# A change to a kernel

A Trainium2 kernel in raw Bass. Each change is traced through the code before it is run; then its result is given, and at the end why.

## The inputs

From the reference program:

~~~python
kernel_name = 'mk_adaln_d1_jaxref_r4_392f64'
~~~

The reference program's inputs, by name, type and shape:

~~~text
L0_attn_x: float32 [8, 512, 256]
L0_attn_gamma_h: float32 [256]
L0_attn_wq_h: float32 [256, 512]
L0_attn_wkv_h: float32 [256, 1024]
L0_attn_wo_h: float32 [512, 256]
L0_attn_ln_g: float32 [256]
L0_attn_ln_b: float32 [256]
L0_attn_wqkv_l: float32 [256, 1536]
L0_attn_wo_l: float32 [512, 256]
L0_attn_rt_q: float32 [256]
L0_attn_rt_kv: float32 [256]
L0_ffn_W_fc: float32 [1024, 256]
L0_ffn_W_proj: float32 [256, 1024]
L0_c: float32 [8, 256]
L0_wmod: float32 [256, 1536]
~~~

## The kernel

This version passes the check below. Parts that the changes do not touch are left out, as marked.

~~~python
from contextlib import ExitStack
import numpy as np
import concourse.bass as bass
from concourse import mybir
F32 = mybir.dt.float32
F32R = mybir.dt.float32r
BF16 = mybir.dt.bfloat16
I32 = mybir.dt.int32
ALU = mybir.AluOpType
ACT = mybir.ActivationFunctionType
AX = mybir.AxisListType
P = 128
B, N, D = 8, 512, 256
H, DH = 8, 64
INNER = H * DH
W = 64
SEL = 256
F = 4 * D
STEPS = 5
T = N // P
KD = D // P
PAIRS = H // 2
NW = N // W
# ... lines 24 to 95 stand in the diff
    return [u for s in range(SLOTS) for u in slot_units(s, first, last)]
# ... lines 97 to 103 stand in the diff
    "tail": [("LX", 2), ("LX", 3), ("Z3", 0), ("Z3", 1), ("FC", 0), ("FC", 1), ("FC", 2), ("YA", 0),
             ("Z3", 2), ("Z3", 3)]
            + [u for i in range(3, 2 * FT) for u in (("FC", i), ("YA", i - 2))]
# ... lines 107 to 130 left out
    bank, before = i % BANKS, i // BANKS
# ... lines 132 to 140 left out
        half, f = divmod(i, FT)
        return f, slice(half * N // 2, (half + 1) * N // 2)
    return i, slice(0, N)
def norm_tokens(segment, i):
    half, k = divmod(i, KD)
    tiles = half_tiles(half if segment == "tail" else None)
# ... lines 147 to 163 stand in the diff
        def sb(name, shape, dt=F32):
            return ctx.enter_context(nc.sbuf_tensor(name, shape, dt))
        def sem(name):
            return ctx.enter_context(nc.semaphore(name))
# ... lines 168 to 204 left out
        tie = late[:, 1536:1792].bitcast(BF16).rearrange("p (t n) -> p t n", t=T)
        qT = sb("qT", [P, 2, N])
# ... lines 207 to 217 stand in the diff
            "p (t n) -> p t n", t=T)
        qT_r = qT[:, :, :].rearrange("p a (c n) -> p (a c) n", c=2)
        kT_r = kT[:, :, :].rearrange("p a (c n) -> p (a c) n", c=2)
        hoT = late[:, 0:1024].rearrange("p (t n) -> p t n", t=PAIRS)
# ... lines 222 to 224 left out
        lx = sb("lx", [P, T, D])
# ... lines 226 to 231 left out
        hid = sb("hid", [P, 3, N])
        hid_parts = [sb(f"hid_parts{i}", [P, 2, N], F32R) for i in range(2)]
        hid_relu = hid[:, 0:2, :]
# ... lines 235 to 257 stand in the diff
        drained = [sem(f"drained{i}") for i in range(BANKS)]
        consts_made = sem("consts_made")
        zeros_made = sem("zeros_made")
        zero_rows_stored = sem("zero_rows_stored")
# ... lines 262 to 269 left out
        wmlp_loaded = sem("wmlp_loaded")
# ... lines 271 to 277 left out
        low_made = sem("low_made")
        scores_ready = sem("scores_ready")
        min_ready = sem("min_ready")
        exp_ready = sem("exp_ready")
        inv_ready = sem("inv_ready")
        probs_ready = sem("probs_ready")
        pT_ready = sem("pT_ready")
# ... lines 285 to 290 stand in the diff
        mv3_ready = sem("mv3_ready")
# ... lines 292 to 333 left out
        def wait_drained(eng, segment, b, *units):
            last = {}
            for u in sorted(units, key=BANKED[segment].index):
                bank, before = bank_use(segment, b, u)
                last[bank] = before + 1
            for bank, count in last.items():
                eng.wait_ge(drained[bank], count)
# ... lines 341 to 375 left out
        def final(eng, n, half):
            sp2 = spikes[:, half, :].rearrange("p (t d) -> p t d", t=2)
            eng.wait_ge(gate_b_loaded, 16 * n + 16)
            eng.wait_ge(y_free, 2 * n + half + 3)
            eng.tensor_tensor(sp2, sp2, gate_b[:, :].unsqueeze(1).to_broadcast([P, 2, D]),
                              ALU.mult).then_inc(out_chain, 1)
            eng.wait_ge(out_chain, 2 * n + half + 1)
            eng.tensor_tensor(sp2, sp2, x2_rows(n)[:, 2 * half:2 * half + 2, :], ALU.add).then_inc(final_ready, 1)
# ... lines 384 to 387 left out
        def _(sp):
# ... lines 389 to 396 left out
            for i, a in enumerate((rt_q, rt_kv)):
                sp.dma_start(router[:, i, :], a.partition_broadcast(P)).then_inc(small_loaded, 16)
            load_wmod(slice(2 * D, 6 * D), wmod_rest_loaded)
# ... lines 400 to 413 stand in the diff
            sp.dma_start(raw_wkv[0], wkv_h[0:P, :]).then_inc(wr_loaded, 16)
# ... lines 415 to 443 left out
            def iteration(segment, b, first=False, last=False):
                if not last:
                    sp.wait_ge(xT_high, 2 * b + 2)
                    sp.dma_start(xa[:, :, :], batch(x, b + 1)).then_inc(x_loaded, 16)
# ... lines 448 to 454 stand in the diff
                    wait_drained(sp, segment, b, ("LO", 3))
# ... lines 456 to 458 left out
                else:
                    wait_drained(sp, segment, b, ("WP", 3))
                sp.dma_start(lx[:, :, :], batch(x, b)).then_inc(lx_loaded, 16)
# ... lines 462 to 479 left out
        def _(pool):
# ... lines 481 to 486 left out
                               pattern=[[-1, P]], channel_multiplier=1).then_inc(consts_made, 1)
# ... lines 488 to 494 stand in the diff
                ts = slice(tiles.start, tiles.stop)
                pool.tensor_scalar(veps[:, i, ts], mv[:, i, ts, 1], 1e-5, 1.0, ALU.add, ALU.mult).then_inc(chain, 1)
                pool.wait_ge(chain, count)
                return pool.tensor_tensor(rstd[:, i, ts], veps[:, i, ts], neg_half[:, ts], ALU.pow)
            def rstd1(n):
# ... lines 500 to 502 left out
            def rstd2(n):
# ... lines 504 to 514 left out
            def norm_rows(segment, n):
# ... lines 516 to 523 left out
            def scatter(segment, n, r, t):
                if t == 0:
                    wait_drained(pool, segment, n - 1, ("RK", r))
                    pool.wait_ge(hn_ready, n + 1)
                    if not (isinstance(n, int) and n == 0):
                        pool.wait_ge(sorted_loaded, 32 * n)
                    seal_waits(pool)
                pool.indirect_dma_start(out=sorted_rows[r], out_offset=bass.IndirectOffsetOnAxis(
                    ap=rank[:, r, t:t + 1], axis=0), in_=hn[:, t, :], in_offset=None).then_inc(scattered, 16)
# ... lines 533 to 551 left out
            def rstd3(n, half=None):
                count = n + 1 + (half or 0)
                pool.wait_ge(mv3_ready, count)
                seal_waits(pool)
                rstd_of(2, pool_chain3, count, half_tiles(half)).then_inc(rstd3_ready, 1)
# ... lines 557 to 561 left out
            def add_x(segment, b, u):
                kind, t = u
                n = light_batch(segment, b, u)
                rows = lg_last[:, t, :] if kind == "LX" else lg[:, t % 2, :]
                pool.wait_ge(lx_loaded, 16 * n + 16)
                wait_drained(pool, segment, b, u)
                pool.tensor_tensor(lx[:, t, :], lx[:, t, :], rows, ALU.add).then_inc(lx_ready, 1)
            def unit(segment, b, u):
                kind, i = u
                if kind == "FC":
                    if segment != "tail" or i % 2 == 0:
                        square_low(pool, segment, b, i)
                elif kind == "ZT":
                    low_part(segment, b, i)
                elif kind in ("LO", "LX"):
                    add_x(segment, b, u)
            def iteration(segment, b, first=False, last=False):
# ... lines 579 to 613 stand in the diff
                for t in range(T):
                    scatter("start", 0, r, t)
# ... lines 616 to 628 left out
        def _(act):
# ... lines 630 to 647 left out
            def unit(segment, b, u):
# ... lines 649 to 687 left out
                elif kind == "HT":
                    ps, _ = drain(segment, b, u)
                    for k in range(KD):
                        ins = act.activation(hT[0][:, i, k, :], ps[:, k * SEL:(k + 1) * SEL], ACT.Identity,
                                             scale=gamma_cols[:, 1, k:k + 1])
                    ins.then_inc(hT_high, 1)
                elif kind == "FC":
# ... lines 695 to 700 left out
                    _, cols = chunk_tokens(segment, i)
                    act.activation(hid_relu[:, i % 2, cols], ps[:, cols], ACT.Relu).then_inc(free, 1)
# ... lines 703 to 707 left out
            def routed_weights(k):
                act.wait_ge(wr_loaded, 48)
                act.activation(wq_r[0][:, k, :], raw_wq[:, k, :], ACT.Copy).then_inc(high_made, 1)
                act.activation(wkv_r[0][:, k, :], raw_wkv[k], ACT.Copy).then_inc(high_made, 1)
            def exp_step(n, s):
# ... lines 713 to 748 stand in the diff
                        exp_step(n + 2, slot_at(s + 2, last))
                    for u in slot_units(s, first, last):
# ... lines 751 to 766 left out
        def _(pe):
# ... lines 768 to 779 left out
            def unit(segment, b, u):
# ... lines 781 to 806 left out
                elif kind in ("HQ", "HK"):
                    r = 0 if kind == "HQ" else 1
                    if i == 0:
                        pe.wait_ge(hT_high, 2 * b + 1 + r)
                        if bank_use(segment, b, u)[0] != bank_use(segment, b, ("HT", r))[0]:
                            wait_drained(pe, segment, b, ("HT", r))
# ... lines 813 to 817 left out
                elif kind == "HV":
                    ins = split_product(ps[:, :], lambda p, k, cc: hT[p][:, 1, k, cc], slice(i * P, i * P + P),
# ... lines 820 to 826 stand in the diff
                elif kind in ("HO", "HX"):
                    pe.wait_ge(oT_copied, SLOTS * b if kind == "HO" else SLOTS * b + LAST_ORDER.index(SLOTS - 1) + 1)
# ... lines 829 to 835 left out
                elif kind == "Z3":
                    k, tiles, _ = norm_tokens(segment, i)
# ... lines 838 to 862 left out
                elif kind == "FC":
# ... lines 864 to 869 left out
                    f, cols = chunk_tokens(segment, i)
# ... lines 871 to 887 left out
            def scores(segment, b, n, s):
                if n > 0:
# ... lines 890 to 909 stand in the diff
                        wait_drained(pe, segment, b, ("HQ", p // 2), ("HK", p // 2))
                    for h, c in ((0, 0), (1, 1), (1, 0), (0, 1)):
                        query = j * P + c * W
# ... lines 913 to 915 left out
                ins.then_inc(scores_ready, 1)
            def turn(n, s):
                pe.wait_ge(probs_ready, n + 1)
                if n > 0:
# ... lines 920 to 962 stand in the diff
                for s in range(SLOTS):
                    n = SLOTS * b + s
# ... lines 965 to 971 left out
                if not last:
                    wait_drained(pe, segment, b, *PROJECTED_AHEAD)
# ... lines 974 to 998 left out
            for u in SEGMENTS["start"]:
                if u == ("NQ", 0):
                    pe.wait_ge(low_made, KD)
# ... lines 1002 to 1005 left out
            wait_drained(pe, "start", -1, *PROJECTED_AHEAD)
            iteration("first", 0, first=True)
# ... lines 1008 to 1018 stand in the diff
                bank, before = bank_use(segment, b, unit)
                dve.wait_ge(filled[bank], before + 1)
                return ps_unit[bank], drained[bank]
            def stats1(n, tiles=range(T)):
# ... lines 1023 to 1034 left out
            def center(n, tiles=range(T)):
                if n == 0:
                    wait_drained(dve, "setup", 0, ("MB", 0))
                elif tiles.start == 0:
                    dve.wait_ge(mod_a_loaded, 16 * n)
                dve.wait_ge(mv1_ready, n + 1)
                for t in tiles:
                    ins = dve.scalar_tensor_tensor(out=xa[:, t, :], in0=xa[:, t, :], scalar=mv[:, 0, t, 0:1],
                                                   in1=mod_a[:, 0, :], op0=ALU.subtract, op1=ALU.mult)
                if tiles.stop == T:
                    ins.then_inc(ln_chain, 1)
# ... lines 1046 to 1062 left out
            def router_scores(n, r):
                if isinstance(n, int) and n == 0 and r == 0:
                    dve.wait_ge(small_loaded, 80)
                if r == 1:
                    dve.wait_ge(score_ready, 2 * n + 1)
                for t in range(T):
                    ins = dve.tensor_tensor_reduce(products[:, t, :], h1[:, t, :], router[:, r, :], 1.0, 0.0,
                                                   ALU.mult, ALU.add, score[:, r, t:t + 1])
                ins.then_inc(score_ready, 1)
# ... lines 1072 to 1131 left out
            def third_norm(n, half=None):
                count = n + 1 + (half or 0)
                dve.wait_ge(mv3_ready, count)
                dve.wait_ge(rstd3_ready, count)
                for t in half_tiles(half):
                    ins = dve.tensor_scalar(gathered[:, t, :], x2_rows(n)[:, t, :], mv[:, 2, t, 0:1], rstd[:, 2, t:t + 1],
                                            ALU.subtract, ALU.mult)
                ins.then_inc(z3_ready, 1)
            def neuron(b, half, step, chunks=FT):
# ... lines 1141 to 1149 left out
                dve.wait_ge(lif_chain, done + step - 1)
                dve.scalar_tensor_tensor(out=spk, in0=yh, scalar=THRESHOLDS[step - 1], in1=spk, op0=ALU.is_gt,
# ... lines 1152 to 1174 stand in the diff
                if kind in ("WF", "WP"):
                    ps, free = drain(segment, b, u)
                    dve.wait_ge(high_made, WF_HIGH + FIRST_WEIGHTS.index(u) + 1)
                    dve.tensor_tensor(mlp_weight(1, u), ps[:, :], mlp_weight(0, u).bitcast(F32),
                                      ALU.subtract).then_inc(free, 1)
                elif kind in ("V", "NV", "HV"):
# ... lines 1181 to 1183 left out
                    dve.tensor_copy(v_r[:, i, :] if kind == "HV" else v[:, i, :], ps[:, :]).then_inc(free, 1)
# ... lines 1185 to 1197 left out
                elif kind in ("LO", "LX"):
# ... lines 1199 to 1203 left out
                    rows = lg_last[:, i, :] if kind == "LX" else lg[:, i % 2, :]
# ... lines 1205 to 1212 left out
            def routed_weights(k):
                dve.wait_ge(high_made, KD + 1 + 2 * k)
                dve.tensor_tensor(wq_r[1][:, k, :], raw_wq[:, k, :], wq_r[0][:, k, :].bitcast(F32),
                                  ALU.subtract).then_inc(low_made, 1)
# ... lines 1217 to 1279 stand in the diff
                ins.then_inc(setup_chain, 1)
                dve.wait_ge(setup_chain, step[0])
# ... lines 1282 to 1300 left out
            cols = ps[:, 0:4 * B].rearrange("p (q b) -> p q b", q=4)
# ... lines 1302 to 1304 left out
            for k in range(KD):
                dve.wait_ge(high_made, k + 1)
                dve.tensor_tensor(wqkv[1][:, k, :], raw_wqkv[k], wqkv[0][:, k, :].bitcast(F32),
                                  ALU.subtract).then_inc(low_made, 1)
# ... lines 1309 to 1311 left out
            dve.tensor_scalar(mod_norm[:, 0:D], ps[0:B, D:2 * D], 1.0, None, ALU.add).then_inc(free, 1)
# ... lines 1313 to 1316 left out
            high_part("start", -1, ("ZT", 0))
            high_part("start", -1, ("ZT", 1))
# ... lines 1319 to 1324 stand in the diff
            dve.tensor_scalar(mod_gate[:, D:2 * D], mod_gate[:, D:2 * D], 1.0 / STEPS, None,
                              ALU.mult).then_inc(mod_ready, 1)
            dve.tensor_scalar(gamma_cols[:, 1, :], gamma_cols[:, 0, :], float(D) ** 0.5, None,
                              ALU.mult).then_inc(low_made, 1)
# ... lines 1329 to 1340 left out
                iteration("loop", b)
# ... lines 1342 to 1351 stand in the diff
            for i in range(KD):
                high_part("tail", B, ("Z3", i))
# ... lines 1354 to 1384 left out
~~~

## The check

Each version is built for the chip and then run in the instruction-level simulator with its race detector on. The run must end, and the outputs must be finite and agree with the reference within bounds. A version can fail by a data race, a semaphore race, a deadlock, NaN or inf, wrong values, a read of memory that it has not written, or a refusal by the build. The simulator fills memory that was never written with NaN and refuses most reads of bytes that still belong to an earlier tile.

## Change 1, to the kernel above

~~~diff
--- before.py
+++ after.py
@@ -24,72 +24,63 @@
 FT = F // P
 WF_HIGH = 3 * KD
 LOW_PARTS = 3 * KD + 1
-LIGHT = PAIRS * T
+SPAN = 2
+LIGHT = PAIRS * T // SPAN
 HEAVY = PAIRS * (SEL // P)
 SLOTS = LIGHT + HEAVY
 SCALE = DH ** -0.5
 BANKS = 2
 SLOT_UNITS = {
-    0: [("HT", 0), ("K", 1), ("HT", 1)],
-    1: [("V", 3), ("HO", 0)],
-    2: [("HO", 1)],
-    3: [("Q", 2)],
-    4: [("K", 2), ("LO", 3)],
-    5: [("Q", 3)],
-    6: [("K", 3)],
-    7: [("HV", 1)],
-    8: [("HV", 0)],
-    9: [("Z3", 0), ("Z3", 1), ("HQ", 0)],
-    10: [("HK", 0), ("FC", 0)],
-    11: [("FC", 1), ("SR", 0)],
-    12: [("FC", 2), ("YA", 0)],
-    13: [("FC", 3), ("YA", 1)],
-    14: [("FC", 4), ("YA", 2), ("RK", 0), ("SR", 1)],
-    15: [("FC", 5), ("YA", 3)],
-    16: [("HQ", 1), ("FC", 6), ("YA", 4)],
-    17: [("HK", 1), ("FC", 7), ("YA", 5)],
-    18: [("YA", 6), ("ZT", 0), ("ZT", 1), ("RK", 1)],
-    19: [("YA", 7), ("NQ", 0)],
-    20: [("NK", 0), ("NV", 0)],
-    21: [("LO", 0), ("NV", 1)],
-    22: [("LO", 1), ("NQ", 1)],
-    23: [("LO", 2), ("NV", 2)],
+    0: [("HT", 0), ("Q", 2), ("HT", 1), "stats1a", ("K", 2), "stats1b"],
+    1: [("HO", 0), "center_a", ("V", 3), ("HO", 1), "center_b", ("LO", 3), "modulate"],
+    2: [("Q", 3), ("HV", 0), ("K", 3), ("HV", 1)],
+    3: [("HQ", 0), "add", "stats3a", ("HK", 0), "stats3b", "norm3"],
+    4: [("Z3", 0), ("Z3", 1), "stats2", ("FC", 0), "router0", ("FC", 1), "router1"],
+    5: [("SR", 0), ("FC", 2), ("YA", 0), ("FC", 3), "compare0a", "compare0b", ("YA", 1)],
+    6: [("FC", 4), ("YA", 2), ("RK", 0), ("SR", 1), ("FC", 5), "norm2", ("YA", 3)],
+    7: [("FC", 6), ("YA", 4), "compare1a", ("FC", 7), "compare1b"],
+    8: [("HQ", 1), ("YA", 5)],
+    9: [("HK", 1), ("YA", 6), ("RK", 1)],
+    10: [("ZT", 0), ("ZT", 1), ("YA", 7)],
+    11: [("NQ", 0), "y01", "y02", ("NK", 0), "y03"],
+    12: [("NV", 0), "y04", ("LO", 0), "y05", "y11"],
+    13: [("NQ", 1), "y12", ("LO", 1), "y13"],
+    14: [("NK", 1), "y14", ("LO", 2), "y15"],
+    15: [("NV", 1), ("NV", 2)],
 }
-LAST_ORDER = [*range(LIGHT // 2), *range(LIGHT, SLOTS)] + [p * T + m for m in range(T) for p in (2, 3)]
+LAST_ORDER = [*range(LIGHT // 2), *range(LIGHT, SLOTS)] + [p * T // SPAN + m for m in range(T // SPAN) for p in (2, 3)]
 LAST_UNITS = {
-    0: [("HT", 0), ("K", 1), ("HT", 1)],
-    1: [("V", 3), ("HO", 0), ("HO", 1)],
-    2: [("HQ", 0)],
-    3: [("HK", 0), ("LO", 3)],
-    4: [("HV", 1)],
-    5: [("HQ", 1)],
-    6: [("HK", 1)],
-    7: [("HV", 0)],
-    8: [("Z3", 0), ("Z3", 1)],
-    9: [("FC", 0), ("Q", 2)],
-    10: [("FC", 1), ("K", 2)],
-    11: [("FC", 2), ("YA", 0)],
-    12: [("FC", 3), ("YA", 1)],
-    13: [("Q", 3), ("FC", 4), ("YA", 2)],
-    14: [("K", 3)],
-    15: [("FC", 5), ("YA", 3)],
-    16: [("FC", 6), ("YA", 4)],
-    17: [("FC", 7), ("YA", 5)],
-    18: [("HX", 0), ("HX", 1)],
-    19: [("YA", 6), ("YA", 7)],
-    20: [("LX", 0)],
-    22: [("LX", 1)],
+    0: [("HT", 0), ("HQ", 0), ("HT", 1), ("HK", 0)],
+    1: [("HO", 0), ("V", 3), ("HO", 1), ("LO", 3)],
+    2: [("HV", 0), ("HV", 1), ("HQ", 1)],
+    3: [("HK", 1), "add", "stats3a", "stats3b", "norm3"],
+    4: [("Z3", 0), ("Z3", 1)],
+    5: [("FC", 0), ("Q", 2)],
+    6: [("FC", 1), ("K", 2)],
+    7: [("FC", 2), ("YA", 0)],
+    8: [("FC", 3), ("YA", 1)],
+    9: [("Q", 3), ("FC", 4), ("YA", 2)],
+    10: [("K", 3)],
+    11: [("FC", 5), ("YA", 3)],
+    12: [("FC", 6), ("YA", 4), ("FC", 7), ("YA", 5)],
+    13: [("HX", 0), ("HX", 1), ("YA", 6), ("YA", 7)],
+    14: ["y01", "y02", "y03", "y04", "y05"],
+    15: [("LX", 0), ("LX", 1), "y11", "y12", "y13", "y14", "y15"],
 }
-FIRST_UNITS = {8: [("WF", 0)], 9: [("WF", 1)], 10: [("WF", 2)], 11: [("WF", 3), ("WP", 0)], 12: [("WP", 1)],
-               13: [("WP", 2), ("WP", 3)]}
+TILE_HALVES = {"a": range(T // 2), "b": range(T // 2, T)}
+POOL_SLOTS = {"rstd1": 0, "gather": 1, "rstd3": 3, "rstd2": 4, "norm_rows": 4, "scatter0": 6, "scatter1": 10}
+LAST_POOL_SLOTS = {"gather": 1, "rstd3": 3, "tail_gather": 13}
+FIRST_UNITS = {4: [("WF", 0), ("WF", 1)], 5: [("WF", 2), ("WF", 3), ("WP", 0)], 6: [("WP", 1), ("WP", 2), ("WP", 3)]}
 FIRST_WEIGHTS = [u for units in FIRST_UNITS.values() for u in units]
 EARLIER_UNITS = [(k, i) for k in ("HO", "Z3", "FC", "YA") for i in range(FT)] + [("LO", T - 1)]
-PROJECTED_AHEAD = [("NQ", 1), ("NV", 0), ("NV", 1), ("NV", 2)]
-def slot_units(slot, first, last):
+PROJECTED_AHEAD = [("NQ", 1), ("NK", 1), ("NV", 0), ("NV", 1), ("NV", 2)]
+def slot_work(slot, first, last):
     if last:
         return LAST_UNITS.get(slot, [])
-    units = [u for u in SLOT_UNITS[slot] if not (first and u in EARLIER_UNITS)]
-    return units + FIRST_UNITS.get(slot, []) if first else units
+    work = [u for u in SLOT_UNITS[slot] if not (first and u in EARLIER_UNITS)]
+    return work + FIRST_UNITS.get(slot, []) if first else work
+def slot_units(slot, first, last):
+    return [u for u in slot_work(slot, first, last) if isinstance(u, tuple)]
 def slot_at(position, last):
     return LAST_ORDER[position] if last and 0 <= position < SLOTS else position % SLOTS
 def iteration_units(first, last):
@@ -97,7 +88,7 @@
 SEGMENTS = {
     "setup": [("SC", 0), ("MB", 0), ("MC", 0)] + [("MR", i) for i in range(3)],
     "start": [("ZT", 0), ("ZT", 1), ("SR", 0), ("NQ", 0), ("NK", 0), ("RK", 0), ("NV", 0), ("SR", 1), ("NV", 1),
-              ("NQ", 1), ("NV", 2), ("RK", 1)],
+              ("NQ", 1), ("NV", 2), ("RK", 1), ("NK", 1)],
     "first": iteration_units(True, False),
     "loop": iteration_units(False, False),
     "last": iteration_units(False, True),
@@ -147,17 +138,28 @@
     return k, tiles, slice(tiles.start * P, tiles.stop * P)
 def half_tiles(half):
     return range(T) if half is None else range(half * T // 2, (half + 1) * T // 2)
-def score_columns(s, part):
+def light_slot(s):
+    p, i = divmod(s, T // SPAN)
+    return p, i * SPAN
+def slot_parts(s):
+    return [(w, k) for w in range(2) for k in range(SPAN if s < LIGHT else 1)]
+def key_columns(s, w, k):
     if s >= LIGHT:
         return 0, SEL
-    m = s % T
-    return (W if m == 0 and part == 0 else 0), (2 * W if m == T - 1 and part == 1 else 3 * W)
-def probs_columns(s, part):
-    lo, hi = score_columns(s, part)
-    first = part * SEL if s >= LIGHT else (1 - part) * 3 * W
+    m = light_slot(s)[1] + k
+    return (W if m == 0 and w == 0 else 0), (2 * W if m == T - 1 and w == 1 else 3 * W)
+def score_columns(s, w, k):
+    lo, hi = key_columns(s, w, k)
+    return slice(k * 3 * W + lo, k * 3 * W + hi)
+def probs_columns(s, w, k):
+    lo, hi = key_columns(s, w, k)
+    first = w * SEL if s >= LIGHT else k * 6 * W + (1 - w) * 3 * W
     return slice(first + lo, first + hi)
 def probs_buffer(n):
-    return n % (T + 1)
+    return n % 3
+def spread_count(n):
+    b, position = divmod(n, SLOTS)
+    return LIGHT * b + sum(slot_at(i, b == B - 1) < LIGHT for i in range(position))
 def adaln_block_kernel(nc, x, gamma_h, wq_h, wkv_h, wo_h, ln_g, ln_b, wqkv_l, wo_l, rt_q, rt_kv,
                        w_fc, w_proj, c, wmod, out):
     with ExitStack() as ctx:
@@ -207,11 +209,11 @@
         kT = sb("kT", [P, 2, N])
         v = sb("v", [P, T, INNER])
         v_r = sb("v_r", [P, SEL // P, INNER])
-        probs = sb("probs", [P, T + 1, 2 * SEL])
-        probsT = sb("probsT", [P, 512])
-        row_min = sb("row_min", [P, 3, 2])
-        row_sum = sb("row_sum", [P, 3, 2])
-        row_inv = sb("row_inv", [P, 3, 2])
+        probs = sb("probs", [P, 3, SPAN * 6 * W])
+        probsT = sb("probsT", [P, SPAN * 6 * W])
+        row_min = sb("row_min", [P, 3, 2, SPAN])
+        row_sum = sb("row_sum", [P, 3, 2, SPAN])
+        row_inv = sb("row_inv", [P, 3, 2, SPAN])
         loT = sb("loT", [P, PAIRS, N])
         routed = sb("routed", [P, 2, 2, D])
         products = routed[:, 0, :, :].rearrange("p t d -> p (t d)").bitcast(BF16).rearrange(
@@ -235,23 +237,21 @@
         lg = hid[:, 0, :].rearrange("p (a d) -> p a d", a=2)
         hid_square = hid[:, 2, :]
         spikes = sb("spikes", [P, 2, 2 * D])
-        membrane = sb("membrane", [P, 2, 2 * D])
         raw_wmod = [loT[:, 0:3, :].rearrange("p t n -> p (t n)"), late[:, 0:1536]]
         raw_wqkv = [hid[:, :, :].rearrange("p t n -> p (t n)"),
-                    probs[:, 0:3, :].rearrange("p a n -> p (a n)")]
+                    probs[:, 0:2, :].rearrange("p a n -> p (a n)")]
         raw_wq = loT[:, 2:4, :]
         raw_wkv = [hid[:, 0:2, :].rearrange("p t n -> p (t n)"), v_r[:, :, :].rearrange("p t n -> p (t n)")]
         raw_wfc = [x2[:, :, :], spikes[:, :, :].rearrange("p a n -> p (a n)").rearrange("p (t d) -> p t d", t=T)]
-        raw_wproj = [membrane[:, :, :].rearrange("p a n -> p (a n)"), lx[:, :, :].rearrange("p a n -> p (a n)")]
+        raw_wproj = [hid[:, 0:2, :].rearrange("p t n -> p (t n)"), lx[:, :, :].rearrange("p a n -> p (a n)")]
         silu = hn[0:B, 0:3, :]
         siluT = sb("siluT", [P, KD, B])
         silu_first = h1[:, 0, :].rearrange("p (k n) -> p k n", k=KD)
         mod_norm, mod_gate, gates, gates_abs = (v[0:B, i, :] for i in range(4))
-        gates_sign = probsT[0:B, :]
+        gates_sign = probsT[0:B, 0:2 * D]
         ps_scores = ctx.enter_context(nc.psum_tensor("ps_scores", [P, 2, 512], F32))
         ps_turned = ctx.enter_context(nc.psum_tensor("ps_turned", [P, 2, 512], F32))
-        ps_pT = ps_turned[:, :, 0:SEL]
-        ps_oT = ps_turned[:, :, SEL:SEL + P]
+        ps_oT = [t[:, :, 6 * W:6 * W + P] for t in (ps_turned, ps_scores)]
         ps_y = [ctx.enter_context(nc.psum_tensor(f"ps_y{i}", [P, 512], F32)) for i in range(2)]
         ps_unit = [ctx.enter_context(nc.psum_tensor(f"ps_unit{i}", [P, 512], F32)) for i in range(BANKS)]
         filled = [sem(f"filled{i}") for i in range(BANKS)]
@@ -285,6 +285,7 @@
         pT_copied = sem("pT_copied")
         oT_ready = sem("oT_ready")
         oT_copied = sem("oT_copied")
+        spread_copied = sem("spread_copied")
         ln_chain = sem("ln_chain")
         mv1_ready = sem("mv1_ready")
         mv2_ready = sem("mv2_ready")
@@ -400,14 +401,14 @@
             sp.dma_start(raw_wkv[1], wkv_h[P:2 * P, :]).then_inc(wr_loaded, 16)
             sp.wait_ge(zeros_made, 1)
             sp.dma_start(routed_out[0:SEL, :].rearrange("(p r) d -> p (r d)", p=P),
-                         probs[:, T, :]).then_inc(zero_rows_stored, 16)
+                         probsT[:, 0:2 * D]).then_inc(zero_rows_stored, 16)
             sp.dma_start(wo_light[:, :, :], wo_l.rearrange("(t p) n -> p t n", p=P)).then_inc(wo_loaded, 16)
             sp.dma_start(wo_heavy[:, :, :], wo_h.rearrange("(t p) n -> p t n", p=P)).then_inc(wo_loaded, 16)
             for i in range(2):
                 sp.dma_start(raw_wfc[i],
                              w_fc[i * 512:(i + 1) * 512, :].rearrange("(t p) d -> p t d", p=P)
                              ).then_inc(wmlp_loaded, 16)
-                sp.dma_start(raw_wproj[i], w_proj[i * P:(i + 1) * P, :]).then_inc(wmlp_loaded, 16)
+            sp.dma_start(raw_wproj[1], w_proj[P:2 * P, :]).then_inc(wmlp_loaded, 16)
             wait_drained(sp, "setup", 0, ("MR", 2))
             sp.dma_start(raw_wq, wq_h.rearrange("(k p) n -> p k n", p=P)).then_inc(wr_loaded, 16)
             sp.wait_ge(low_made, KD)
@@ -448,7 +449,10 @@
                     sp.wait_ge(xT_low, 2 * b + 2)
                     sp.dma_start(mod_a[:, :, :].rearrange("p a d -> p (a d)"),
                                  mod_row(b + 1, 0, 2)).then_inc(mod_a_loaded, 16)
-                if not first:
+                if first:
+                    sp.wait_ge(low_made, LOW_PARTS)
+                    sp.dma_start(raw_wproj[0], w_proj[0:P, :]).then_inc(wmlp_loaded, 16)
+                else:
                     sp.wait_ge(final_ready, 2 * b - 1)
                     sp.dma_start(gate_b[:, :], mod_row(b - 1, 3, 4)).then_inc(gate_b_loaded, 16)
                     store_ho(segment, b)
@@ -488,7 +492,7 @@
             pool.affine_select(out=later[:, :], in_=later[:, :], compare_op=ALU.is_gt, fill=0.0, base=0,
                                pattern=[[1, P]], channel_multiplier=-1).then_inc(consts_made, 1)
             pool.memset(veps[:, :, :], 1.0).then_inc(final_ready, 1)
-            pool.memset(probs[:, T - 1:T + 1, :], 0.0).then_inc(zeros_made, 1)
+            pool.memset(probsT[:, :], 0.0).then_inc(zeros_made, 1)
             pool.wait_ge(consts_made, 6)
             pool.wait_ge(final_ready, 1)
             def rstd_of(i, chain, count, tiles=range(T)):
@@ -579,35 +583,32 @@
                 for s in range(SLOTS):
                     for u in slot_units(s, first, last):
                         unit(segment, b, u)
-                    if not last and s == 3:
+                    at = LAST_POOL_SLOTS if last else POOL_SLOTS
+                    if not last and s == at["rstd1"]:
                         rstd1(b + 1)
-                    if not first:
-                        if s == 3:
-                            gather(b - 1, last)
-                        if s == (6 if last else 7):
-                            rstd3(b - 1)
-                        if last and s == 19:
-                            gather(b, True, in_tail=True)
-                        if s == 23:
-                            final(pool, b - 1, 0)
-                    if s == 3:
+                    if not first and s == at["gather"]:
+                        gather(b - 1, last)
+                    if not first and s == at["rstd3"]:
+                        rstd3(b - 1)
+                    if last and s == at["tail_gather"]:
+                        gather(b, True, in_tail=True)
+                    if s == at["gather"]:
                         save_rank(b)
                     if not last:
-                        if s == 10:
+                        if s == at["rstd2"]:
                             rstd2(b + 1)
-                        if s == 11:
+                        if s == at["norm_rows"]:
                             norm_rows(segment, b + 1)
-                        if 15 <= s < 15 + T:
-                            scatter(segment, b + 1, 0, s - 15)
-                        if 18 <= s < 18 + T:
-                            scatter(segment, b + 1, 1, s - 18)
+                        for r in range(2):
+                            if at[f"scatter{r}"] <= s < at[f"scatter{r}"] + T:
+                                scatter(segment, b + 1, r, s - at[f"scatter{r}"])
+                    if not first and s == SLOTS - 1:
+                        final(pool, b - 1, 0)
                 if not first:
                     final(pool, b - 1, 1)
             rstd1(0)
             rstd2(0)
             norm_rows("start", 0)
-            pool.wait_ge(low_made, KD)
-            pool.memset(probs[:, 0, :], 0.0).then_inc(zeros_made, 1)
             for k in range(KD):
                 low_part("start", -1, k)
             for r in range(2):
@@ -713,36 +714,36 @@
                 act.wait_ge(min_ready, n + 1)
                 if isinstance(n, int) and n == 0:
                     act.wait_ge(zero_rows_stored, 16)
-                    act.wait_ge(zeros_made, 2)
-                for part in range(2):
-                    lo, hi = score_columns(s, part)
-                    ins = act.activation(probs[:, probs_buffer(n), probs_columns(s, part)],
-                                         ps_scores[:, part, lo:hi], ACT.Exp,
-                                         bias=row_min[:, n % 3, part:part + 1], scale=-1.0,
-                                         accum_out=row_sum[:, n % 3, part:part + 1])
+                    act.wait_ge(low_made, KD)
+                for w, k in slot_parts(s):
+                    ins = act.activation(probs[:, probs_buffer(n), probs_columns(s, w, k)],
+                                         ps_scores[:, w, score_columns(s, w, k)], ACT.Exp,
+                                         bias=row_min[:, n % 3, w, k:k + 1], scale=-1.0,
+                                         accum_out=row_sum[:, n % 3, w, k:k + 1])
                 ins.then_inc(exp_ready, 1)
             def normalize(n, s):
                 act.wait_ge(inv_ready, n + 1)
-                for part in range(2):
-                    rows = probs[:, probs_buffer(n), probs_columns(s, part)]
-                    ins = act.activation(rows, rows, ACT.Identity, scale=row_inv[:, n % 3, part:part + 1])
+                for w, k in slot_parts(s):
+                    rows = probs[:, probs_buffer(n), probs_columns(s, w, k)]
+                    ins = act.activation(rows, rows, ACT.Identity, scale=row_inv[:, n % 3, w, k:k + 1])
                 ins.then_inc(probs_ready, 1)
             def copy_pT(n, s):
                 act.wait_ge(pT_ready, n + 1)
                 if not (isinstance(n, int) and n == 0):
                     act.wait_ge(oT_ready, n)
                 if s < LIGHT:
-                    act.activation(probsT[:, 0:6 * W].rearrange("p (i c n) -> p c i n", i=3, c=2),
-                                   ps_pT[:, :, 0:3 * W].rearrange("p c (i n) -> p c i n", i=3),
+                    act.activation(probsT[:, :].rearrange("p (i c n) -> p c i n", i=3 * SPAN, c=2),
+                                   ps_turned[:, :, 0:SPAN * 3 * W].rearrange("p c (i n) -> p c i n", i=3 * SPAN),
                                    ACT.Copy).then_inc(pT_copied, 1)
                 else:
-                    act.activation(probsT[:, :].rearrange("p (c n) -> p c n", c=2), ps_pT,
+                    act.activation(probsT[:, 0:2 * SEL].rearrange("p (c n) -> p c n", c=2), ps_turned[:, :, 0:SEL],
                                    ACT.Copy).then_inc(pT_copied, 1)
             def iteration(segment, b, first=False, last=False):
                 for s in range(SLOTS):
                     n = SLOTS * b + s
-                    if first and s in (1, 2):
-                        routed_weights(s - 1)
+                    if first and s == 1:
+                        for k in range(KD):
+                            routed_weights(k)
                     if not (first and s == 0):
                         copy_pT(n - 1, slot_at(s - 1, last))
                     if not (last and s + 2 >= SLOTS):
@@ -820,7 +821,9 @@
                                         lambda p, k, cc: wkv_r[p][:, k, cc], slice(INNER, 2 * INNER))
                 elif kind in ("LO", "LX"):
                     slots = SLOTS * light_batch(segment, b, u)
-                    pe.wait_ge(oT_copied, slots + (LAST_ORDER.index(LIGHT - T + i) + 1 if kind == "LX" else LIGHT))
+                    slots += LAST_ORDER.index(LIGHT - T // SPAN + i // SPAN) + 1 if kind == "LX" else LIGHT
+                    pe.wait_ge(oT_copied, slots)
+                    pe.wait_ge(spread_copied, spread_count(slots))
                     for p in range(PAIRS):
                         ins = pe.matmul(ps[:, 0:D], loT[:, p, i * P:(i + 1) * P], wo_light[:, p, :],
                                         start=(p == 0), stop=(p == PAIRS - 1))
@@ -890,20 +893,19 @@
                     pe.wait_ge(exp_ready, n)
                 heads = [slice(h * DH, (h + 1) * DH) for h in range(2)]
                 if s < LIGHT:
-                    p, m = divmod(s, T)
+                    p, m0 = light_slot(s)
                     if s == 0:
                         wait_drained(pe, segment, b, ("NQ", 0), ("NK", 0))
-                    if m == 0 and p == 1:
-                        wait_drained(pe, segment, b, ("K", 1))
-                    if m == 0 and p > 1:
+                    if m0 == 0 and p > 1:
                         wait_drained(pe, segment, b, ("Q", p), ("K", p))
-                    for h, c in ((0, 0), (1, 1), (1, 0), (0, 1)):
-                        w = h ^ c
-                        lo, hi = score_columns(s, w)
-                        first_key, query = m * P + (w - 1) * W, m * P + w * W
-                        ins = pe.matmul(ps_scores[c * W:(c + 1) * W, w, lo:hi],
-                                        qT[heads[h], p % 2, query:query + W],
-                                        kT[heads[h], p % 2, first_key + lo:first_key + hi], start=True, stop=True)
+                    for k in range(SPAN):
+                        for h, c in ((0, 0), (1, 1), (1, 0), (0, 1)):
+                            w = h ^ c
+                            lo, hi = key_columns(s, w, k)
+                            first_key, query = (m0 + k) * P + (w - 1) * W, (m0 + k) * P + w * W
+                            ins = pe.matmul(ps_scores[c * W:(c + 1) * W, w, score_columns(s, w, k)],
+                                            qT[heads[h], p % 2, query:query + W],
+                                            kT[heads[h], p % 2, first_key + lo:first_key + hi], start=True, stop=True)
                 else:
                     p, j = divmod(s - LIGHT, SEL // P)
                     if j == 0 and p % 2 == 0:
@@ -920,43 +922,49 @@
                     pe.wait_ge(pT_copied, n)
                 if n > 1:
                     pe.wait_ge(oT_copied, n - 1)
-                for i in range(3 if s < LIGHT else 4):
+                for i in range(SPAN * 3 if s < LIGHT else 4):
                     for c in range(2):
-                        run = (i - 1) % 3 if s < LIGHT else i ^ 2 * c
+                        run = i // 3 * 3 + (i - 1) % 3 if s < LIGHT else i ^ 2 * c
                         rows = slice(c * W, (c + 1) * W)
-                        ins = pe.transpose(ps_pT[:, c, i * W:(i + 1) * W],
+                        ins = pe.transpose(ps_turned[:, c, i * W:(i + 1) * W],
                                            probs[rows, probs_buffer(n), run * P:(run + 1) * P], ident[rows, rows])
                 ins.then_inc(pT_ready, 1)
             def attend(segment, b, n, s):
                 pe.wait_ge(pT_copied, n + 1)
                 if n > 0:
                     pe.wait_ge(oT_copied, n)
+                if s < LIGHT:
+                    pe.wait_ge(spread_copied, spread_count(n))
+                    pe.wait_ge(exp_ready, min(n + 4, SLOTS * B))
                 halves = [slice(i * W, (i + 1) * W) for i in range(2)]
                 if s < LIGHT:
-                    p, m = divmod(s, T)
-                    if p == 0 and m == 2:
+                    p, m0 = light_slot(s)
+                    if p == 0 and m0 + SPAN == T:
                         wait_drained(pe, segment, b, ("V", 3))
-                    turned = probsT[:, 0:6 * W].rearrange("p (i c n) -> p i c n", i=3, c=2)
                     cols = [slice(p * P + h * DH, p * P + (h + 1) * DH) for h in range(2)]
-                    for g, h in ((0, 0), (1, 1), (1, 0), (0, 1)):
-                        both = probsT[halves[g], h * W:h * W + 2 * (3 - 2 * h) * W].rearrange(
-                            "p (w n) -> p w n", w=2)[:, :, 0:W]
-                        ins = pe.matmul(ps_oT[halves[h], g, :], v[halves[g], m, cols[h]], both,
-                                        start=True, stop=m == (T - 1, 0)[g])
-                    for g, h in ((0, 0), (1, 1), (1, 0), (0, 1)):
-                        if m != (T - 1, 0)[g]:
-                            w = 1 - g
-                            ins = pe.matmul(ps_oT[halves[h], g, w * W:(w + 1) * W], v[halves[g], m + 1 - 2 * g, cols[h]],
-                                            turned[halves[g], 2, h ^ w, :], start=False, stop=True)
+                    for k in range(SPAN):
+                        m, rows = m0 + k, probsT[:, k * 6 * W:(k + 1) * 6 * W]
+                        turned = rows.rearrange("p (i c n) -> p i c n", i=3, c=2)
+                        for g, h in ((0, 0), (1, 1), (1, 0), (0, 1)):
+                            both = rows[halves[g], h * W:h * W + 2 * (3 - 2 * h) * W].rearrange(
+                                "p (w n) -> p w n", w=2)[:, :, 0:W]
+                            ins = pe.matmul(ps_oT[k][halves[h], g ^ k * h, :], v[halves[g], m, cols[h]], both,
+                                            start=True, stop=m == (T - 1, 0)[g])
+                        for g, h in ((0, 0), (1, 1), (1, 0), (0, 1)):
+                            if m != (T - 1, 0)[g]:
+                                w = 1 - g
+                                ins = pe.matmul(ps_oT[k][halves[h], g ^ k * h, w * W:(w + 1) * W],
+                                                v[halves[g], m + 1 - 2 * g, cols[h]],
+                                                turned[halves[g], 2, h ^ w, :], start=False, stop=True)
                 else:
                     p, _ = divmod(s - LIGHT, SEL // P)
                     if s == LIGHT:
                         wait_drained(pe, segment, b, ("HV", 0), ("HV", 1))
-                    turned = probsT[:, :].rearrange("p (c i n) -> p i c n", c=2, i=4)
+                    turned = probsT[:, 0:2 * SEL].rearrange("p (c i n) -> p i c n", c=2, i=4)
                     cols = [slice(p * P + h * DH, p * P + (h + 1) * DH) for h in range(2)]
                     for t in range(2):
                         for g, h in ((0, 0), (1, 1), (1, 0), (0, 1)):
-                            ins = pe.matmul(ps_oT[halves[h], g, :], v_r[halves[g], t, cols[h]],
+                            ins = pe.matmul(ps_oT[0][halves[h], g, :], v_r[halves[g], t, cols[h]],
                                             turned[halves[g], 2 * h + t, :, :], start=(t == 0), stop=(t == 1))
                 ins.then_inc(oT_ready, 1)
             def iteration(segment, b, first=False, last=False):
@@ -1008,11 +1016,9 @@
             for b in range(1, B - 1):
                 iteration("loop", b)
             iteration("last", B - 1, last=True)
-            unit("tail", B, ("LX", 2))
             attend("tail", B, SLOTS * B - 1, LIGHT - 1)
             for u in SEGMENTS["tail"]:
-                if u != ("LX", 2):
-                    unit("tail", B, u)
+                unit("tail", B, u)
         @block.vector
         def _(dve):
             def drain(segment, b, unit):
@@ -1152,23 +1158,38 @@
                                          op1=ALU.add).then_inc(y_free if step == STEPS else lif_chain, 1)
             def minimum(n, s):
                 dve.wait_ge(scores_ready, n + 1)
-                (lo, hi), other = score_columns(s, 0), score_columns(s, 1)
-                if (lo, hi) == other:
-                    ins = dve.tensor_reduce(row_min[:, n % 3, :], ps_scores[:, :, lo:hi], AX.X, ALU.min)
-                else:
-                    dve.tensor_reduce(row_min[:, n % 3, 0:1], ps_scores[:, 0, lo:hi], AX.X, ALU.min)
-                    lo, hi = other
-                    ins = dve.tensor_reduce(row_min[:, n % 3, 1:2], ps_scores[:, 1, lo:hi], AX.X,
-                                            ALU.min)
+                if s >= LIGHT:
+                    dve.tensor_reduce(row_min[:, n % 3, :, 0], ps_scores[:, :, 0:SEL], AX.X,
+                                      ALU.min).then_inc(min_ready, 1)
+                    return
+                for w in range(2):
+                    if key_columns(s, w, 0) == key_columns(s, w, 1):
+                        ins = dve.tensor_reduce(row_min[:, n % 3, w, :], ps_scores[:, w, 0:SPAN * 3 * W].rearrange(
+                            "p (k n) -> p k n", k=SPAN), AX.X, ALU.min)
+                    else:
+                        for k in range(SPAN):
+                            ins = dve.tensor_reduce(row_min[:, n % 3, w, k:k + 1],
+                                                    ps_scores[:, w, score_columns(s, w, k)], AX.X, ALU.min)
                 ins.then_inc(min_ready, 1)
             def invert(n, s):
                 dve.wait_ge(exp_ready, n + 1)
-                dve.reciprocal(row_inv[:, n % 3, :], row_sum[:, n % 3, :]).then_inc(inv_ready, 1)
+                if s < LIGHT:
+                    dve.reciprocal(row_inv[:, n % 3, :, :], row_sum[:, n % 3, :, :]).then_inc(inv_ready, 1)
+                else:
+                    dve.reciprocal(row_inv[:, n % 3, :, 0], row_sum[:, n % 3, :, 0]).then_inc(inv_ready, 1)
+            def copy_spread(n, s):
+                if s >= LIGHT:
+                    return
+                p, m = light_slot(s)
+                dve.wait_ge(oT_ready, n + 1)
+                dve.wait_ge(scores_ready, min(n + 5, SLOTS * B))
+                dve.tensor_reduce(loT[:, p, (m + 1) * P:(m + 2) * P], ps_oT[1].rearrange("p g n -> p n g"), AX.X,
+                                  ALU.add).then_inc(spread_copied, 1)
             def copy_out(n, s):
                 dve.wait_ge(oT_ready, n + 1)
                 dve.wait_ge(pT_copied, min(n + 2, SLOTS * B))
-                dst, (p, m) = (loT, divmod(s, T)) if s < LIGHT else (hoT, divmod(s - LIGHT, SEL // P))
-                dve.tensor_reduce(dst[:, p, m * P:(m + 1) * P], ps_oT.rearrange("p g n -> p n g"), AX.X,
+                dst, (p, m) = (loT, light_slot(s)) if s < LIGHT else (hoT, divmod(s - LIGHT, SEL // P))
+                dve.tensor_reduce(dst[:, p, m * P:(m + 1) * P], ps_oT[0].rearrange("p g n -> p n g"), AX.X,
                                   ALU.add).then_inc(oT_copied, 1)
             def unit(segment, b, u):
                 kind, i = u
@@ -1217,63 +1238,48 @@
                 dve.wait_ge(high_made, KD + 2 + 2 * k)
                 dve.tensor_tensor(wkv_r[1][:, k, :], raw_wkv[k], wkv_r[0][:, k, :].bitcast(F32),
                                   ALU.subtract).then_inc(low_made, 1)
-            NEURON = {20: [(0, 1), (0, 2)], 21: [(0, 3), (0, 4)], 22: [(0, 5), (1, 1), (1, 2)],
-                      23: [(1, 3), (1, 4), (1, 5)]}
-            LAST_NEURON = {20: [(0, 1), (0, 2), (0, 3)], 21: [(0, 4), (0, 5), (1, 1)], 22: [(1, 2), (1, 3)],
-                           23: [(1, 4), (1, 5)]}
-            def stages(segment, b, s, first, last):
-                if last:
-                    if s == 6:
-                        add_rows(b - 1)
-                        stats3(b - 1)
-                    if s == 7:
-                        third_norm(b - 1)
-                    for half, step in LAST_NEURON.get(s, []):
-                        neuron(b, half, step)
-                    return
-                if not first:
-                    if s == 6:
-                        add_rows(b - 1)
-                        stats3(b - 1, tiles=range(1))
-                    if s == 7:
-                        stats3(b - 1, tiles=range(1, T))
-                    if s == 8:
-                        third_norm(b - 1)
-                    for half, step in NEURON.get(s, []):
-                        neuron(b, half, step)
-                if s == 1:
-                    stats1(b + 1, range(2))
-                if s == 2:
-                    stats1(b + 1, range(2, T))
-                if s in (3, 4):
-                    center(b + 1, range(2 * (s - 3), 2 * (s - 2)))
-                if s == 5:
+            def row_stage(segment, b, name, first):
+                if name == "add" and not first:
+                    add_rows(b - 1)
+                elif name in ("stats3a", "stats3b") and not first:
+                    stats3(b - 1, tiles=TILE_HALVES[name[-1]])
+                elif name == "norm3" and not first:
+                    third_norm(b - 1)
+                elif name[0] == "y" and not first:
+                    neuron(b, int(name[1]), int(name[2]))
+                elif name in ("stats1a", "stats1b"):
+                    stats1(b + 1, TILE_HALVES[name[-1]])
+                elif name in ("center_a", "center_b"):
+                    center(b + 1, TILE_HALVES[name[-1]])
+                elif name == "modulate":
                     modulate(b + 1)
-                if s == 10:
+                elif name == "stats2":
                     stats2(b + 1)
-                    router_scores(b + 1, 0)
-                if s == 11:
-                    router_scores(b + 1, 1)
-                if s in (12, 13):
-                    compare(segment, b + 1, 0, range(2 * (s - 12), 2 * (s - 11)))
-                if s == 14:
+                elif name in ("router0", "router1"):
+                    router_scores(b + 1, int(name[-1]))
+                elif name in ("compare0a", "compare0b", "compare1a", "compare1b"):
+                    compare(segment, b + 1, int(name[7]), TILE_HALVES[name[-1]])
+                elif name == "norm2":
                     second_norm(b + 1)
-                if s in (15, 16):
-                    compare(segment, b + 1, 1, range(2 * (s - 15), 2 * (s - 14)))
             def iteration(segment, b, first=False, last=False):
                 for s in range(SLOTS):
                     n = SLOTS * b + s
-                    if first and s in (2, 3):
-                        routed_weights(s - 2)
+                    if first and s == 2:
+                        for k in range(KD):
+                            routed_weights(k)
                     if not (last and s + 1 >= SLOTS):
                         invert(n + 1, slot_at(s + 1, last))
+                    if not (first and s < 2):
+                        copy_spread(n - 2, slot_at(s - 2, last))
                     if not (last and s + 2 >= SLOTS):
                         minimum(n + 2, slot_at(s + 2, last))
                     if not (first and s < 2):
                         copy_out(n - 2, slot_at(s - 2, last))
-                    for u in slot_units(s, first, last):
-                        unit(segment, b, u)
-                    stages(segment, b, s, first, last)
+                    for u in slot_work(s, first, last):
+                        if isinstance(u, tuple):
+                            unit(segment, b, u)
+                        else:
+                            row_stage(segment, b, u, first)
             step = [0]
             def link(ins):
                 step[0] += 1
@@ -1319,6 +1325,7 @@
             wait_drained(dve, "setup", 0, ("MR", 1), ("MR", 2))
             link(dve.scalar_tensor_tensor(out=gates_abs, in0=gates, scalar=-1.0, in1=gates, op0=ALU.mult, op1=ALU.max))
             link(dve.tensor_scalar(gates_abs, gates_abs, 0.25, None, ALU.max))
+            dve.wait_ge(zero_rows_stored, 16)
             link(dve.tensor_scalar(gates_sign, gates, 0.0, 2.0, ALU.is_ge, ALU.mult))
             link(dve.scalar_tensor_tensor(out=mod_gate, in0=gates_sign, scalar=-1.0, in1=gates_abs,
                                           op0=ALU.add, op1=ALU.mult))
@@ -1342,10 +1349,11 @@
             iteration("last", B - 1, last=True)
             add_rows(B - 1, 0)
             stats3(B - 1, 0)
-            copy_out(SLOTS * B - 2, slot_at(SLOTS - 2, True))
+            third_norm(B - 1, 0)
+            for n in (SLOTS * B - 2, SLOTS * B - 1):
+                copy_spread(n, slot_at(n % SLOTS, True))
+                copy_out(n, slot_at(n % SLOTS, True))
             unit("tail", B, ("LX", 2))
-            third_norm(B - 1, 0)
-            copy_out(SLOTS * B - 1, slot_at(SLOTS - 1, True))
             unit("tail", B, ("LX", 3))
             add_rows(B - 1, 1)
             stats3(B - 1, 1)
~~~

### Trace

1. Hunks, in order.
 - Constants: SPAN = 2, LIGHT = 16 // 2 = 8, SLOTS = 16. Slot tables now carry named row stages. PROJECTED_AHEAD gains ("NK", 1).
 - Segment "start" gains ("NK", 1). Helpers `light_slot`, `slot_parts`, `key_columns`, `score_columns` and `probs_columns` are new or rewritten. `probs_buffer` is n % 3, and `spread_count` is new.
 - Buffers: `probs` [P, 3, 768], `probsT` [P, 768], and row_min/sum/inv gain a SPAN axis. `membrane` is gone. `raw_wqkv[1]` is probs[:, 0:2], `raw_wproj[0]` is on `hid`, and `ps_oT[1]` is on `ps_scores` columns 384:512.
 - Semaphore `spread_copied` is new. SP takes its zero source from `probsT` and loads `raw_wproj[0]` later.
 - Pool: memset of `probsT` only, the second memset removed, slots moved.
 - ACT: exp and normalize loop over (w, k), and copy_pT covers SPAN * 3 blocks. PE: scores, turn, attend and LO/LX. DVE: minimum, invert, copy_spread, row_stage, the setup wait and the tail.

2. PSUM columns. Light scores use k*192+lo to k*192+hi, at most 384. Heavy scores use 0:256. Turned blocks use i*64 for i < 6, so 0:384. Both outputs use 384:512. Nothing overlaps, and each operand stays inside one 2 KiB bank.

3. Can `ps_oT[1]` collide with score traffic? Take light slot m.
 - PE attend(m) waits `exp_ready` for m+4, so exp(m+3), and hence minimum(m+3), has finished reading the banks.
 - copy_spread(m) waits `oT_ready` m+1 and `scores_ready` m+5, so scores(m+4) has landed.
 - DVE issues minimum(m+4) after copy_spread(m). exp(m+4) waits `min_ready` m+5, and scores(m+5) waits `exp_ready` m+5.
 - attend(m+1), if light, waits spread_count(m+1) and exp(m+4).
 Every pair of engines on these banks is ordered. At the end, both `min(..., SLOTS * B)` give 128, which is reached.

4. Accumulation bits and row tiles. The Trainium skill's PSUM page says a first matmul clears the bits of its bank and the quadrants it writes. For k = 1 the bank is g^h and the half is h, giving (0,0), (0,1), (1,0), (1,1) for the four pairs, all distinct. The second loop adds into the same places. The row tile is g = bank ^ half, and light scores use row tile h = w ^ c for bank w, half c. The mapping is the same, so two row tiles never share a bank and quadrant. The sum over g is unchanged by the swap.

5. Turn and copy indices. For i = 0..5, `i // 3 * 3 + (i - 1) % 3` gives 2, 0, 1, 5, 3, 4. Each k keeps the order run 2, 0, 1, and copy_pT lays i, c, n into 384 columns per k. `rows` for k = 1 is 384:768. These agree.

6. Three probs buffers. exp_step(n+2) in slot n follows copy_pT(n-1), which waits `pT_ready` n, so turn(n-1) has read buffer (n+2) % 3. `row_min` is similarly covered by exp(n-1) before scores(n+2). Reuse is ordered.

7. Who writes each buffer before its first read? Slot 0 uses buffer 0 and slot 1 uses buffer 1. `raw_wqkv[1]` covers both in full (1536 elements), so their masked columns hold finite weights. The new `act.wait_ge(low_made, KD)` keeps exp from overwriting them early.

8. Buffer 2 is first used by n = 2. light_slot(2) = (1, 0), so m0 = 0. For w = 0, k = 0, key_columns gives (64, 192), and probs_columns gives 192+64 to 192+192 = 256:384. For w = 1, k = 0 it is 0:192. For k = 1 it is 576:768 and 384:576. Columns 192:256 are therefore written by neither exp(2) nor normalize(2).

9. Does something else fill probs[:, 2, 192:256]? The removed line `pool.memset(probs[:, T - 1:T + 1, :], 0.0)` used to clear old buffers 3 and 4, whose first light users were s = 3 (right edge) and s = 4 (left edge). Old buffers 1 and 2 came from `raw_wqkv[1]`, and old buffer 0 from the second memset, also removed. Now the memset is `probsT` only, the weight view stops at buffer 1, and no printed view or write reaches buffer 2. Some setup lines are left out; the printed ones show no writer.

10. Is it read? turn(2) runs i = 2 with run = 1, which is columns 128:256, for c = 0 and c = 1. So `pe.transpose` reads 64 columns of never-written SBUF, which the simulator holds as NaN, and writes NaN into ps_turned partitions 64:128, columns 128:192. copy_pT(2) then reads it, on the way to probsT.

11. Does it reach an output? At m = 0 the edge test `m != (T - 1, 0)[g]` skips g = 1, and `both` reads only i = 0 and 1. A transpose keeps a column's NaN in that output partition. So the NaN stays in an intermediate; final values alone would not show it. The check, however, also lists NaN and a read of unwritten memory among the ways to fail, and this read happens on every schedule.

12. Schedule of projections. HQ 0 in slot 3 follows scores(5), the last reader of qT[:, 0]. HQ 1 in slot 8 follows scores(7). NQ 0 in slot 11 and NQ 1 in slot 13 follow scores(9) and scores(15). scores(n+2) for p = 1 is covered by PROJECTED_AHEAD. In the last pass, Q 2 at position 5 follows scores at position 7, and Q 3 at 9 follows position 11. V 3 is waited for at m0 = 2.

13. LO/LX waits. For LX 0, LAST_ORDER.index(6) is 13, so the wait is 112+14 = 126, met by copy_out of position 13 in slot 15. For LX 2, index(7) + 1 = 16 gives 128, and spread_count(128) = 64, the total of light slots. No hang.

14. Setup. low_made totals 2 + 1 + 4 = 7 = LOW_PARTS, so the `raw_wproj[0]` load starts after `raw_wkv` on `hid` is consumed. LO 0 writes `lg` only in slot 12, after WP is drained. `gates_sign` waits for `zero_rows_stored`. SBUF shrinks. The handlers for NK 1 and the neuron body are left out, so they stay open.

15. Weighing. The attention handshake, bank use and slot order hold in the printed lines. The one certain fault is the first transpose of buffer 2, which carries NaN from unwritten columns onward in the first iteration. The simulator fills unwritten memory with NaN, so the likeliest report is a non-finite value on the way, with an unwritten-read report next. A pass remains possible if only outputs are tested, since the NaN is never consumed by attend.

Verdict before the run: it produces NaN or inf (chance of passing: 42 in 100).

### Result

The version produced NaN or inf.

~~~text
NonfiniteError: ps_turned has 8192 nan elements, 8.333333333333332%
~~~

## Trying a fix

Steps 8 to 10 already found this. The 8192 elements of `ps_turned` are 64 partitions by 64 columns by two banks. Over copy_pT(2)'s 128 by 2 by 384 view, that is 8.33 percent. A repair can initialize buffer 2 before exp(2).

~~~diff
--- before.py
+++ after.py
@@ -400,5 +400,5 @@
             load_wmod(slice(2 * D, 6 * D), wmod_rest_loaded)
             sp.dma_start(raw_wkv[1], wkv_h[P:2 * P, :]).then_inc(wr_loaded, 16)
-            sp.wait_ge(zeros_made, 1)
+            sp.wait_ge(zeros_made, 2)
             sp.dma_start(routed_out[0:SEL, :].rearrange("(p r) d -> p (r d)", p=P),
                          probsT[:, 0:2 * D]).then_inc(zero_rows_stored, 16)
@@ -493,4 +493,5 @@
                                pattern=[[1, P]], channel_multiplier=-1).then_inc(consts_made, 1)
             pool.memset(veps[:, :, :], 1.0).then_inc(final_ready, 1)
+            pool.memset(probs[:, 2, :], 0.0).then_inc(zeros_made, 1)
             pool.memset(probsT[:, :], 0.0).then_inc(zeros_made, 1)
             pool.wait_ge(consts_made, 6)
@@ -716,4 +717,5 @@
                     act.wait_ge(zero_rows_stored, 16)
                     act.wait_ge(low_made, KD)
+                    act.wait_ge(zeros_made, 2)
                 for w, k in slot_parts(s):
                     ins = act.activation(probs[:, probs_buffer(n), probs_columns(s, w, k)],
~~~

Buffer 2 holds zeros before ACT's first exp, so turn(2) reads finite columns 192:256; later uses find them finite. Both memsets count into `zeros_made`, and SP and ACT wait for the full 2, so no increment is left uncounted by either. No memory is added. The risk is a left-out waiter on `zeros_made`, or a later fault in the handshake or the projections that the early NaN hid. Chance of passing: 74 in 100.

The patched version passed the check.

The run confirms that the fault is gone, and the check finds no second one behind it; the patched version was not run on a chip. It cures the fault by writing the bytes before use. `act.wait_ge(zeros_made, 2)` repeats an order that `zero_rows_stored` already carries through SP. SP now also waits for the memset of `probs`. No part of the change is given up. The three hunks passed together; none was tested alone.

## Why change 1 failed

The rule that decides is the check's own: memory never written is filled with NaN, so a full-width transpose whose whole output a later copy reads needs every source column written first, even those whose results are skipped after that copy. Before the change, `raw_wqkv[1]` and the Pool memsets met that rule for each `probs` buffer. The view holds 1536 elements in both versions, which was three buffers of 512 and is now two of 768; the Pool memset of the buffers beyond the view was removed.

With two memsets on `zeros_made`, a count of 1 no longer shows that `probsT` is cleared, so SP must wait for 2.

On a chip only leftover bytes would be turned. At `m = 0`, `both` takes `i` 0 and 1, and the test `m != (T - 1, 0)[g]` skips partitions 64 to 127 of `i = 2`, so no output uses them.

The trace in hindsight. Steps 8 to 10 decided it and hold. The verdict was right. Step 12 names scores(9) as the reader ahead of NQ 0, but `("HQ", p // 2)` serves heavy pairs 0 and 1, so the last heavy reader of `qT[:, 0]` is likely scores(11), issued in slot 9; the order still holds. Step 9 rested on left-out setup lines having no writer, which the NaN confirms. Step 2 says that each operand stays inside one bank; that holds for the printed PE outputs, but `copy_pT`, `copy_spread` and `copy_out` each read both banks of their tensor, which did no harm here. Step 14 left NK 1 and the neuron body open; the patched version passed with the same lines, so the check finds no fault there.

To carry over. When a rotating buffer's count or size changes, or the memsets or staging views that first fill it change, check for each buffer index who writes the columns that edge slots mask out before a full-width transpose reads them.
